# A change to a kernel

A Trainium2 kernel in raw Bass. Each change is traced through the code before it is run; then its result is given, and at the end why.

## The inputs

From the reference program:

~~~python
kernel_name = 'mk_recurrent_d2_jaxref_r8_3aef9d'
~~~

The reference program's inputs, by name, type and shape:

~~~text
L0_attn_hidden_states: float32 [8, 512, 128]
L0_attn_W_q: float32 [128, 128]
L0_attn_W_k: float32 [128, 128]
L0_attn_W_v: float32 [128, 128]
L0_attn_W_b: float32 [128, 4]
L0_attn_conv_w_q: float32 [128, 4]
L0_attn_conv_w_k: float32 [128, 4]
L0_attn_conv_w_v: float32 [128, 4]
L0_attn_fir_short_w: float32 [4, 32, 3]
L0_attn_fir_long_w: float32 [4, 32, 31]
L0_attn_W_fuse1: float32 [512, 256]
L0_attn_b_fuse1: float32 [256]
L0_attn_W_fuse2: float32 [256, 16]
L0_attn_b_fuse2: float32 [16]
L0_attn_others_log_tau: float32 [4]
L0_attn_norm_w: float32 [32]
L0_attn_W_o: float32 [128, 128]
L0_ffn_gate_w: float32 [128, 8]
L0_ffn_gate_b: float32 [8]
L0_ffn_w1: float32 [8, 128, 512]
L0_ffn_b1: float32 [8, 512]
L0_ffn_w2: float32 [8, 512, 128]
L0_ffn_b2: float32 [8, 128]
L0_ffn_ws1: float32 [128, 512]
L0_ffn_bs1: float32 [512]
L0_ffn_ws2: float32 [512, 128]
L0_ffn_bs2: float32 [128]
L1_attn_Wq: float32 [128, 128]
L1_attn_bq: float32 [128]
L1_attn_Wk: float32 [128, 128]
L1_attn_bk: float32 [128]
L1_ffn_bn_gamma: float32 [128]
L1_ffn_bn_beta: float32 [128]
L1_ffn_w_q: float32 [2048, 128]
L1_ffn_keys_p: float32 [8, 32, 2, 128]
L1_ffn_down: float32 [8192, 128]
L1_ffn_up: float32 [8192, 128]
~~~

## The kernel

This version passes the check below. Parts that the changes do not touch are left out, as marked.

~~~python
from contextlib import ExitStack
import numpy as np
import concourse.bass as bass
from concourse import mybir
F32 = mybir.dt.float32
U32 = mybir.dt.uint32
I32 = mybir.dt.int32
ALU = mybir.AluOpType
ACT = mybir.ActivationFunctionType
AX = mybir.AxisListType
NB, L, D = 8, 512, 128
TOK = NB * L
P = 128
TPB = L // P
NT = TOK // P
H, DK = 4, 32
C = 32
NCH = L // C
ITEMS = NB * NCH
PADV = 30
VW = PADV + L
E, HID = 8, 512
NX = E + 1
MB = HID // P
MT = 2
TT = MT * P
# ... lines 27 to 33 stand in the diff
EB = NE // P
EPS = 1e-5
MIN_FLOOR, MAX_FLOOR = 0.01, 0.1
CREDIT = 2
# ... lines 38 to 55 left out
O_ID, O_BLK, O_ONE, O_GRAM, O_LOC = 0, P, 2 * P, 3 * P, 3 * P + C
# ... lines 57 to 60 left out
SMALLS, SMALL = {}, 0
# ... lines 62 to 65 left out
def gated_two_layer_kernel(nc, a, out):
    ctx = ExitStack()
    with ctx:
        def sb(name, shape):
            return ctx.enter_context(nc.sbuf_tensor(name, shape, F32))
# ... lines 71 to 73 left out
        small = sb("small", [P, SMALL])
# ... lines 75 to 83 left out
        wf1 = sb("wf1", [P, 4, 2 * D])
        wf2 = sb("wf2", [P, 2, 16])
        gatew = sb("gatew", [P, E])
        bs2 = sb("bs2", [1, D])
        acc = sb("acc", [P, NT, D])
# ... lines 89 to 94 stand in the diff
        RK = sb("RK", [P, ITEMS * 2 * C])
        RV = sb("RV", [P, NB * VW])
        RF = sb("RF", [P, 2 * TOK])
        RW = sb("RW", [P, 2 * NX * HID])
        RH = sb("RH", [P, 2 * MB * L])
        RP = sb("RP", [P, H * 16 * 16])
        RT = sb("RT", [P, 2 * L])
        RS = sb("RS", [P, 3 * NB * C])
        beta_it = sb("beta_it", [P, H, C])
        gl = sb("gl", [P, NT, E])
        banks = ctx.enter_context(nc.psum_tensor("bank", [P, 8 * 512], F32))
        pb = [banks[:, i * 512:(i + 1) * 512] for i in range(8)]
        ident = con[:, O_ID:O_ID + P]
# ... lines 108 to 112 left out
        def col(name, n=None):
            o, w = SMALLS[name]
            return small[:, o:o + w] if n is None else small[:, o + n:o + n + 1]
        x_in = RA[:, :].rearrange("p (t d) -> p t d", d=D)
        att = RA[:, :].rearrange("p (h j i) -> p h j i", h=H, j=C)
        dT = RA[:, :].rearrange("p (b l) -> p b l", b=NB)
        kq = RK[:, :].rearrange("p (n s c) -> p n s c", s=2, c=C)
        vT = RV[:, :].rearrange("p (b l) -> p b l", b=NB)
        firs = RF[:, 0:TOK].rearrange("p (b l) -> p b l", b=NB)
        firl = RF[:, TOK:2 * TOK].rearrange("p (b l) -> p b l", b=NB)
        ws1 = RW[:, 0:HID]
        ws2 = RW[:, HID:2 * HID].rearrange("p (m d) -> p m d", m=MB)
        hS = RH[:, 0:MB * L].rearrange("p (m l) -> p m l", m=MB)
        xn = RW[:, 4096:8192].rearrange("p (t d) -> p t d", d=D)
        rc = RW[:, 8192:8192 + NROUTE]
        assert 8192 + NROUTE <= 2 * NX * HID
# ... lines 129 to 138 stand in the diff
        lv_d = nc.dram_tensor("lv_d", (P, ITEMS, 2, C), F32, kind="Internal").ap()
        xs_d = nc.dram_tensor("xs_d", (NTL * TT, D), F32, kind="Internal").ap()
        ys_d = nc.dram_tensor("ys_d", (NTL * TT, D), F32, kind="Internal").ap()
        s = {}
        def S(name):
            if name not in s:
                s[name] = sem(name)
            return s[name]
        block = ctx.enter_context(nc.Block())
        x_d = a["x"].rearrange("(b q p) d -> b p q d", p=P, q=TPB)
# ... lines 149 to 154 stand in the diff
                b = pair * 2
                for r in range(2):
# ... lines 157 to 180 left out
        cst = RA[:, 0:2 * NCH * 3 * C].rearrange("p (r n s c) -> p r n s c", r=2, n=NCH, s=3)
        blocks4 = blocks.rearrange("p (h c) -> p h c", h=H)
        vtok = vT[:, :, PADV:VW]
        tw = scal[:, 0:4 * NT].rearrange("p (n t) -> p n t", n=4)
        itau = scal[:, 4 * NT:4 * NT + H]
        SW = NB * P
        Wn = RW[:, 0:SW].rearrange("p (b c) -> p b c", b=NB)
        Kb = RW[:, SW:3 * SW].rearrange("p (r b c) -> p r b c", r=2, b=NB)
# ... lines 189 to 195 stand in the diff
        kq5 = RK[:, :].rearrange("p (b n s c) -> p b n s c", b=NB, n=NCH, s=2)
        zero = RS[:, 2 * NB * C:]
        hidT = RH[:, 0:4 * L].rearrange("p (r m l) -> p r m l", r=2, m=2)
        lg = RH[:, 4 * L:5 * L].rearrange("p (t h c) -> p t h c", t=NT, h=H)
# ... lines 200 to 209 left out
        rr = RW[:, 15 * L:16 * L]
        oN = RW[:, 16 * L:17 * L]
        xr = RW[:, 17 * L:18 * L].rearrange("p (q d) -> p q d", q=TPB)
        sgt = RP[:, 0:L].rearrange("p (q d) -> p q d", q=TPB)
# ... lines 214 to 221 stand in the diff
            with eng.Fori(1, NB // 2) as pair:
                for r in range(2):
# ... lines 224 to 235 stand in the diff
            for k in range(parts):
                dve.wait_ge(S(loaded[k]), 16)
                with dve.Fori(k * NB // parts, (k + 1) * NB // parts) as b:
# ... lines 239 to 245 left out
            dve.tensor_tensor(t0, me, mo, ALU.add).then_inc(S(v), 1)
            dve.tensor_tensor(t1, me, mo, ALU.subtract).then_inc(S(v), 1)
            dve.tensor_tensor(t2, se, so, ALU.add).then_inc(S(v), 1)
# ... lines 249 to 333 left out
        def tensor_layer1(pe):
# ... lines 335 to 418 left out
            def tile(b, q, r, where):
# ... lines 420 to 422 left out
                for h in range(PH):
# ... lines 424 to 426 left out
                    for e in range(EB):
                        mm = pe.matmul(pb[2 + e // 4][:, (e % 4) * P:(e % 4 + 1) * P],
                                       Z[:, h, e * P:(e + 1) * P],
                                       ident, start=(h == 0 and e % 4 == 0), stop=(h == PH - 1 and e % 4 == 3),
# ... lines 431 to 653 left out
        def _(sp):
# ... lines 655 to 662 left out
            for dst, src in ((wproj[:, 0, :], a["Wq"]), (wproj[:, 1, :], a["Wk"]), (wproj[:, 2, :], a["Wv"]),
# ... lines 664 to 667 left out
                sp.dma_start(dst, src).then_inc(S("ld_w"), 16)
            for dst, src in ((ws1, a["ws1"]), (ws2, a["ws2"].rearrange("(m p) d -> p m d", p=P)),
                             (rc, a["con"][:, NCONST:NCONST + NROUTE])):
                sp.dma_start(dst, src).then_inc(S("ld_w"), 16)
            sp.wait_ge(S("zeros"), 4)
            sp.dma_start(xs_d.rearrange("(p k r) d -> p k (r d)", p=P, r=6),
                         RS[:, 0:6 * D].unsqueeze(1).to_broadcast([P, NTL * TT // (6 * P), 6 * D])).then_inc(S("xs_zero"), 16)
            sp.wait_ge(S("beta_done"), NB + CREDIT)
# ... lines 676 to 723 stand in the diff
            lv_n = lv_d.rearrange("p (b n) s c -> p b n s c", b=NB)
            def chunk_in(n, r):
# ... lines 726 to 737 stand in the diff
                sp.wait_ge(S("x1_done"), b + 1)
                sp.dma_start(xr, x_d[bass.ds(b, 1)].squeeze(0)).then_inc(S("ld_xr"), 16)
            sync_layer1(sp)
        @block.gpsimd
        def _(pool):
            pool.memset(pads[:, 0, :, 0:3], 0.0).then_inc(S("zeros"), 1)
            pool.memset(pads[:, 1, :, 0:3], 0.0).then_inc(S("zeros"), 1)
            pool.memset(vT[:, :, 0:PADV], 0.0).then_inc(S("zeros"), 1)
            pool.memset(RS[:, :], 0.0).then_inc(S("zeros"), 1)
            pool.wait_ge(S("ld_const"), 80)
            pool.wait_ge(S("route"), ROUTED)
# ... lines 749 to 755 left out
            for b in range(NB):
                for q in range(TPB):
                    pool.wait_ge(S("nrm_done"), b + 1 + CREDIT)
                    pool.wait_ge(S("gram_mm"), b * TPB + (q + 1))
                    pool.tensor_tensor(
                        KX[:, q % 2].rearrange("p n (h c) -> p n h c", h=H),
                        kq[:, b * NCH + q * 4:b * NCH + q * 4 + 4, 0, :].unsqueeze(2).to_broadcast([P, 4, H, C]),
                        blocks4.unsqueeze(1).to_broadcast([P, 4, H, C]), ALU.mult).then_inc(S("kx_ready"), 1)
                    n = SCAT0 + 2 * (b * TPB + q)
                    for m in range(n, min(n + 2, 2 * NT)):
# ... lines 766 to 790 stand in the diff
            pool.memset(Gb[1], 0.0).then_inc(S("scan_zero"), 1)
            pool.memset(zero, 0.0).then_inc(S("scan_zero"), 1)
            def keys_spread(n):
                pool.wait_ge(S("sc_s"), n + 1)
                pool.tensor_tensor(
                    Kb[:, n % 2].rearrange("p b (h c) -> p b h c", h=H),
                    kq5[:, :, n:n + 1, 0, :].to_broadcast([P, NB, H, C]),
                    blocks4.unsqueeze(1).to_broadcast([P, NB, H, C]), ALU.mult).then_inc(S("sc_k"), 1)
            def gathers(n):
                if n >= 4:
                    pool.wait_ge(S("mixed"), 4 * (n - 3))
                for q in range(2):
                    for k in range(2):
# ... lines 804 to 817 stand in the diff
                pool.tensor_tensor(mC[:, 0], mC[:, 0], mC[:, 1], ALU.add).then_inc(S("fz_add"), 1)
                pool.tensor_tensor(mC[:, 2], mC[:, 2], mC[:, 3], ALU.add).then_inc(S("fz_add"), 1)
                pool.wait_ge(S("fz_add"), 3 * b + 2 + 3)
                pool.tensor_tensor(oT[:, r], mC[:, 0], mC[:, 2], ALU.add).then_inc(S("fz_add"), 1)
            with pool.Fori(0, NB // 2) as pair:
                b0 = pair * 2
# ... lines 824 to 827 left out
        def _(pe):
# ... lines 829 to 843 left out
            with pe.Fori(0, NB // 2) as pair:
                b0 = pair * 2
# ... lines 846 to 861 left out
            def norm(b, r, k):
                pe.matmul(pb[(7, 2)[k]][:, :], blocks, sq[:, r, k * L:(k + 1) * L], start=True,
# ... lines 864 to 870 stand in the diff
                                   start=True, stop=True)
                mm.then_inc(S("gram_mm"), 1)
            def hidden(b):
                for m in range(MB):
                    pe.wait_ge(S("ha_ready"), b * MB + (m + 1))
                    pe.matmul(pb[m % 2][:, :], ws1[:, m * P:(m + 1) * P], xT[:, seq(b)],
# ... lines 877 to 885 stand in the diff
                mm.then_inc(S("ya_mm"), 1)
            def body(b, r, conv_on, norm_on, products_on, experts_on):
                if products_on:
                    pe.wait_ge(S("gram_v"), b * TPB - TPB)
                if norm_on:
                    pe.wait_ge(S("nrm_rt"), b + 1)
# ... lines 892 to 902 left out
                if norm_on:
                    if isinstance(b, int) and b == 1:
                        pe.wait_ge(S("route"), 11)
                    pe.wait_ge(S("nrm_sq"), b)
                    norm(b - 1, 1 - r, 0)
# ... lines 908 to 977 stand in the diff
                        pe.wait_ge(S("sc_wn"), n + 2)
                        pe.wait_ge(S("sc_s4"), n + 1)
                    o = pb[6][:, b * C:(b + 1) * C]
                    pe.matmul(o, Gb[r][:, b, :], lv[:, r, b, 1, :], start=True, stop=False)
# ... lines 982 to 988 left out
                mm.then_inc(S("sc_s"), 1)
# ... lines 990 to 1010 stand in the diff
                pe.wait_ge(S("fh_ready"), 2 * b + (m + 1))
                srcs = [xT[:, seq(b)], firs[:, bass.ds(b, 1), :].squeeze(1), firl[:, bass.ds(b, 1), :].squeeze(1),
                        dT[:, bass.ds(b, 1), :].squeeze(1)]
# ... lines 1014 to 1059 left out
        def _(act):
# ... lines 1061 to 1064 left out
            act.sem_inc(S("nrm_rt"), CREDIT)
            act.sem_inc(S("gram_a"), CREDIT)
            act.sem_inc(S("ya_out"), CREDIT)
            act.sem_inc(S("sc_wn"), 1)
            act.sem_inc(S("sc_u4"), 1)
            act.sem_inc(S("sc_oe"), CREDIT)
# ... lines 1071 to 1076 left out
            with act.Fori(0, NB // 2) as pair:
                b0 = pair * 2
# ... lines 1079 to 1085 left out
            def gate_beta(b, r):
                act.wait_ge(S("gate_mm"), b + 1 + CREDIT)
                act.activation(beta_sb[:, seq(b)], pb[2 + r][0:H, :], ACT.Sigmoid).then_inc(S("beta_done"), 1)
# ... lines 1089 to 1091 left out
            def hidden(b):
                act.wait_ge(S("ya_mm"), b + 1)
                for m in range(MB):
                    act.wait_ge(S("ha_mm"), b * MB + (m + 1))
                    act.activation(hS[:, m, :], pb[m % 2][:, :], ACT.Gelu,
                                   bias=col("b1", E * MB + m)).then_inc(S("ha_ready"), 1)
# ... lines 1098 to 1104 stand in the diff
                for k in range(3):
                    act.wait_ge(S("conv_mm"), 3 * b + (k + 1))
                    op = act.activation(pads[:, r, k, 3:CW], pb[(2, 3, 6)[k]][:, :], ACT.Copy)
# ... lines 1108 to 1137 left out
            def body(b, r, conv_on, norm_on, products_on, experts_on):
# ... lines 1139 to 1149 left out
                if experts_on:
                    shared_back(b, r)
                if conv_on:
                    conv_out(b, r)
# ... lines 1154 to 1186 stand in the diff
                for k in range(2):
# ... lines 1188 to 1208 stand in the diff
            act.activation(itau, rows[:, 16:20], ACT.Exp, scale=-1.0).then_inc(S("itau"), 1)
            def fuse_gelu(b, r, m):
# ... lines 1211 to 1213 left out
                act.activation(hidT[:, r, m, :], pb[m][:, :], ACT.Gelu, bias=col("bf1", m)).then_inc(S("fh_ready"), 1)
            def exponentials(b):
                act.wait_ge(S("fg"), b * FG + 3)
                act.activation(others, others, ACT.Exp).then_inc(S("fg_e"), 1)
                act.activation(pval, lg[:, bass.ds(b * TPB, TPB), :, 3], ACT.Exp, scale=-1.0).then_inc(S("fg_e"), 1)
# ... lines 1219 to 1249 left out
        def _(dve):
# ... lines 1251 to 1253 left out
            dve.sem_inc(S("gram_v"), TPB)
            dve.sem_inc(S("v_turned"), TPB)
# ... lines 1256 to 1272 left out
            with dve.Fori(0, NB // 2) as pair:
                b0 = pair * 2
# ... lines 1275 to 1316 left out
            def taps(b, r):
                dve.wait_ge(S("conv_evac"), b + 1 + CREDIT)
                dve.wait_ge(S("silu_done"), b + 1)
                for k in range(4):
                    for c3 in range(3):
                        tap, src, dst = col("cw", c3 * 4 + k), pads[:, r, c3, k:k + L], cacc[:, r, c3, :]
# ... lines 1323 to 1328 left out
            def nrm_apply(b, r):
                dve.wait_ge(S("nrm_rt"), b + 1 + CREDIT)
# ... lines 1331 to 1334 left out
            def turn(b, r):
                dve.wait_ge(S(f"cst_out{r}"), 16 * b + (32 - 16 * r))
                dve.wait_ge(S("kv_in"), b + 1)
                dve.transpose(cst[:, r, :, 2, :], kv_in[r][:, 1]).then_inc(S("v_turned"), TPB)
                dve.wait_ge(S("gram_a"), b + 1)
                dve.transpose(kt[:, r], kv_in[r][:, 0]).then_inc(S("k_turned"), 1)
# ... lines 1341 to 1347 stand in the diff
            def route():
                dve.wait_ge(S("ld_w"), 192)
                for k in range(2):
                    dve.memset(run[k][:, 0:RZ, :], 0.0).then_inc(S("route"), 1)
# ... lines 1352 to 1363 left out
                dve.tensor_copy(run[1][:, RZ:, :], rank[:, 1]).then_inc(S("route"), 1)
                rt += 1
                dve.wait_ge(S("route"), rt)
                for k in range(5):
                    d = 1 << k
                    src, dst = run[1 - k % 2], run[k % 2]
                    dve.tensor_tensor(dst[:, RZ:, :], src[:, RZ:, :], src[:, RZ - d:RZ + NT - d, :], ALU.add).then_inc(S("route"), 1)
                    rt += 1
                    dve.wait_ge(S("route"), rt)
                dve.tensor_tensor(place, rank[:, 0], run[0][:, RZ:, :], ALU.add).then_inc(S("route"), 1)
                dve.tensor_tensor(over, cnt.unsqueeze(2).to_broadcast([P, E, NTH]), thr, ALU.is_gt).then_inc(S("route"), 1)
                dve.wait_ge(S("route"), rt + 2)
                dve.tensor_tensor(place, place, rank[:, 1], ALU.subtract).then_inc(S("route"), 1)
                dve.tensor_reduce(tiles_of, over, AX.X, ALU.add).then_inc(S("route"), 1)
                dve.wait_ge(S("route"), rt + 4)
                dve.tensor_tensor(under, tiles_of.unsqueeze(1).to_broadcast([P, E, E]), less, ALU.mult).then_inc(S("route"), 1)
                dve.wait_ge(S("route"), rt + 5)
                dve.tensor_reduce(first_tile, under, AX.X, ALU.add).then_inc(S("route"), 1)
                dve.wait_ge(S("route"), rt + 6)
                dve.tensor_tensor(end_tile, first_tile, tiles_of, ALU.add).then_inc(S("route"), 1)
                dve.tensor_scalar(first_row, first_tile, float(TT), None, ALU.mult).then_inc(S("route"), 1)
                dve.wait_ge(S("route"), rt + 8)
                dve.tensor_tensor(past, tile_no, end_tile.unsqueeze(1).to_broadcast([P, NTL, E]), ALU.is_ge).then_inc(S("route"), 1)
                dve.tensor_tensor(place, place, first_row.unsqueeze(1).to_broadcast([P, NT, E]), ALU.add).then_inc(S("route"), 1)
                dve.wait_ge(S("route"), rt + 10)
                dve.tensor_reduce(tile_of, past, AX.X, ALU.add).then_inc(S("route"), 1)
                dve.wait_ge(S("route"), rt + 11)
                dve.tensor_scalar(eid[:, :], tile_of, float(E - 1), None, ALU.min).then_inc(S("route"), 1)
# ... lines 1392 to 1398 left out
                    dve.tensor_reduce(spots[:, k], chosen, AX.X, ALU.add).then_inc(S("route"), 1)
                    rt += 2
                dve.wait_ge(S("route"), rt)
                dve.tensor_copy(slot[:, :], spots.rearrange("p k t -> p (k t)")).then_inc(S("route"), 1)
# ... lines 1403 to 1415 left out
            dve.tensor_scalar(m1, df, 1.0, None, ALU.add).then_inc(S("topk"), 1)
            dve.wait_ge(S("topk"), 12)
            dve.reciprocal(m1, m1).then_inc(S("topk"), 1)
            dve.wait_ge(S("topk"), 13)
# ... lines 1420 to 1449 stand in the diff
                return dve.tensor_tensor(dst.rearrange("p b (h c) -> p b h c", h=H),
                                         src.unsqueeze(2).to_broadcast([P, NB, H, C]),
                                         blocks4.unsqueeze(1).to_broadcast([P, NB, H, C]), ALU.mult)
            def add_taps(n, first, count):
                b, half = n % NB, n // NB
# ... lines 1455 to 1466 stand in the diff
                    for q in range(2):
                        t = 2 * n + q
                        if k == 1:
                            dve.wait_ge(S("mixed"), 4 * n + q + 1)
                        dve.scalar_tensor_tensor(acc[:, t, :], yg[:, n % 4, q, k, :], tw[:, k, t:t + 1], acc[:, t, :],
                                                 ALU.mult, ALU.add).then_inc(S("mixed"), 1)
            def step(n):
                if n > 0:
# ... lines 1475 to 1492 stand in the diff
                tiles = bass.ds(b * TPB, TPB)
                dve.wait_ge(S("fl_mm"), b + 1 + CREDIT)
                dve.tensor_tensor(lg[:, tiles].rearrange("p t h c -> p t (h c)"),
                                  pb[2][:, 0:64].rearrange("p (q n) -> p q n", q=TPB),
                                  rows[:, 0:16].unsqueeze(1).to_broadcast([P, TPB, 16]),
                                  ALU.add).then_inc(S("fl_done"), 1)
                dve.wait_ge(S("fl_done"), b + 2)
                dve.tensor_tensor(others, lg[:, tiles, :, 0:3],
                                  itau.unsqueeze(1).unsqueeze(3).to_broadcast(b3), ALU.mult).then_inc(S("fg"), 1)
# ... lines 1502 to 1567 left out
def kernel(**inputs):
# ... lines 1569 to 1573 left out
    small = np.concatenate([
# ... lines 1575 to 1598 left out
~~~

## The check

Each version is built for the chip and then run in the instruction-level simulator with its race detector on. The run must end, and the outputs must be finite and agree with the reference within bounds. A version can fail by a data race, a semaphore race, a deadlock, NaN or inf, wrong values, a read of memory that it has not written, or a refusal by the build. The simulator fills memory that was never written with NaN and refuses most reads of bytes that still belong to an earlier tile. The race detector takes semaphore waits and drains, with what follows from them, as order. Queue order serves between TensorE's matmuls and transposes, except in the row-tile case below; on another engine it does not order a compute instruction's write after an earlier compute instruction's read, whatever the distance. It also counts as data races, when nothing orders them, two engines on one PSUM bank and 32-partition quadrant, reads included; two matmuls from different row tiles of one tiling mode into one bank and quadrant; and two Pool instructions in which different Q7 cores both read or both write the same 16 partitions, the cores being counted from each operand's start partition. A wait on an engine's compute instruction covers its earlier compute instructions. Most reads of SBUF or PSUM bytes last written under another tensor's name are refused, padding included.

## Change 1, to the kernel above

~~~diff
--- before.py
+++ after.py
@@ -27,7 +27,8 @@
 NTL = (2 * TOK + E * (TT - 1)) // TT
 NTH = TOK // TT
 EWN = 4
-SCAT0 = 16
+SCAT0 = 24
+NTB = 23
 ROUTED = 25
 PH, NK, PK = 8, 32, 8
 NE = NK * NK
@@ -89,6 +90,7 @@
         bnc_t = sb("bnc", [P, 4])
         scal = sb("scal", [P, 4 * NT + H])
         eb1 = sb("eb1", [P, EWN, MB])
+        eb2_t = sb("eb2", [1, EWN * D])
         slot = ctx.enter_context(nc.sbuf_tensor("slot", [P, 2 * NT], U32))
         eid = ctx.enter_context(nc.sbuf_tensor("eid", [P, NTL], I32))
         RA = sb("RA", [P, NT * D])
@@ -129,10 +131,10 @@
         ew1 = RW[:, 4096:6144].rearrange("p (k n) -> p k n", k=EWN)
         ew2 = RW[:, 6144:8192].rearrange("p (k m d) -> p k m d", k=EWN, m=MB)
         hE = RH[:, 0:2048].rearrange("p (r m l) -> p r m l", r=2, m=MB)
-        xg = RH[:, 2048:2560].rearrange("p (r q d) -> p r q d", r=2, q=MT)
-        xgT = RH[:, 2560:3072].rearrange("p (r l) -> p r l", r=2)
-        yE = RH[:, 3072:3584].rearrange("p (r q d) -> p r q d", r=2, q=MT)
-        eb2 = RH[0:1, 3584:4096].rearrange("p (k d) -> p k d", k=EWN)
+        xg = RH[:, 2048:3072].rearrange("p (r q d) -> p r q d", r=EWN, q=MT)
+        xgT = RH[:, 3072:3584].rearrange("p (r l) -> p r l", r=2)
+        yE = RH[:, 3584:4096].rearrange("p (r q d) -> p r q d", r=2, q=MT)
+        eb2 = eb2_t[:, :].rearrange("p (k d) -> p k d", k=EWN)
         beta_d = nc.dram_tensor("beta_d", (H, ITEMS, C), F32, kind="Internal").ap()
         gram_d = nc.dram_tensor("gram_d", (ITEMS, H, C, C), F32, kind="Internal").ap()
         inv_d = nc.dram_tensor("inv_d", (ITEMS, H, C, C), F32, kind="Internal").ap()
@@ -149,6 +151,8 @@
         out_d = out.rearrange("(b q p) d -> b p q d", p=P, q=TPB)
         def seq(b, n=L):
             return bass.ds(b * n, n)
+        def h_slot(j):
+            return j % 2 if j < NTB else 0
         def staggered(eng, lead, follow):
             lead(0, 0)
             with eng.Fori(0, (NB - 2) // 2) as pair:
@@ -189,7 +193,7 @@
         Ub = RW[:, 3 * SW:4 * SW].rearrange("p (b c) -> p b c", b=NB)
         yg = RW[:, 4 * SW:6 * SW].rearrange("p (s q k d) -> p s q k d", s=4, q=2, k=2)
         Gb = [x.rearrange("p (b c) -> p b c", b=NB) for x in (RT[:, :], RW[:, 8 * SW:9 * SW])]
-        lv = RH[:, 0:4 * NB * C].rearrange("p (r b s c) -> p r b s c", r=2, b=NB, s=2)
+        lv = RH[:, 1024:2048].rearrange("p (r b s c) -> p r b s c", r=2, b=NB, s=2)
         Sb = RP[:, 0:SW].rearrange("p (b c) -> p b c", b=NB)
         U4 = RS[:, 0:NB * C].rearrange("p (b c) -> p b c", b=NB)
         S4 = RS[:, NB * C:2 * NB * C].rearrange("p (b c) -> p b c", b=NB)
@@ -214,8 +218,9 @@
         CONVC = 2 * 12
         ACCC = 2 * TPB
         FIRS = [("s", 0), ("l", 0), ("s", 1), ("l", 1), ("s", 2)] + [("l", k) for k in range(2, 31)]
-        FB = 7
+        FB = 13
         FA = len(FIRS) - FB * NCH // NB
+        EARLY = 3
         def over_stages(eng, body):
             body(0, 0, True, False, False, True)
             body(1, 1, True, True, False, True)
@@ -224,12 +229,29 @@
                     body(pair * 2 + r, r, True, True, True, True)
             body(NB, 0, False, True, True, False)
             body(NB + 1, 1, False, False, True, False)
-        def over_steps(eng, step):
-            with eng.Fori(0, NCH // 2 - 1) as pair:
-                for r in range(2):
-                    step(pair * 2 + r, r, False)
-            step(NCH - 2, 0, False)
-            step(NCH - 1, 1, True)
+        HP = 2
+        diag = RA[:, :].rearrange("p (h x) -> p h x", h=H)[:, :, 0:C * C:C + 1]
+        def substitute(eng, hs, done, prod_at, k0):
+            n_h = hs.stop - hs.start
+            rows_of = att[:, hs]
+            scale = beta_it[:, hs, :]
+            eng.tensor_tensor(rows_of, rows_of, scale.unsqueeze(2).to_broadcast([P, n_h, C, C]),
+                              ALU.mult).then_inc(done, 1)
+            for j in range(1, C - 1):
+                n = C - 1 - j
+                prod = prod_at[:, 0:n_h * j * n].rearrange("p (h k i) -> p h k i", h=n_h, k=j)
+                eng.wait_ge(done, k0 + 2 * j - 1)
+                eng.tensor_tensor(prod, rows_of[:, :, j, j + 1:C].unsqueeze(2).to_broadcast([P, n_h, j, n]),
+                                  rows_of[:, :, 0:j, j].unsqueeze(3).to_broadcast([P, n_h, j, n]),
+                                  ALU.mult).then_inc(done, 1)
+                eng.wait_ge(done, k0 + 2 * j)
+                eng.tensor_tensor(rows_of[:, :, 0:j, j + 1:C], rows_of[:, :, 0:j, j + 1:C], prod,
+                                  ALU.add).then_inc(done, 1)
+            eng.wait_ge(done, k0 + 2 * C - 3)
+            eng.tensor_scalar(diag[:, hs], diag[:, hs], 1.0, None, ALU.add).then_inc(done, 1)
+            eng.wait_ge(done, k0 + 2 * C - 2)
+            eng.tensor_tensor(rows_of, rows_of, scale.unsqueeze(3).to_broadcast([P, n_h, C, C]),
+                              ALU.mult).then_inc(S("inv_ready"), 1)
         def moments(dve, x, sems, loaded):
             v, var, std, done = sems
             parts = len(loaded)
@@ -676,48 +698,55 @@
             sp.dma_start(beta_d, beta_sb.rearrange("h (n c) -> h n c", c=C)).then_inc(S("beta_out"), 16)
             sp.wait_ge(S("beta_out"), 16)
             sp.dma_start(beta_it[:, :, :], beta_d.rearrange("h n c -> n h c")).then_inc(S("beta_in"), 16)
-            with sp.Fori(0, NB // 2) as pair:
-                b0 = pair * 2
-                for r in range(2):
-                    sp.wait_ge(S("gram_v"), (b0 + (r + 1)) * TPB + TPB)
-                    sp.wait_ge(S("v_turned"), (b0 + (r + 1)) * TPB + TPB)
-                    sp.dma_start(gram_d[bass.ds((b0 + r) * NCH, NCH)].rearrange("n h j i -> (h j) n i"),
-                                 cst[:, r, :, 0, :]).then_inc(S(f"cst_out{r}"), 16)
-                    sp.dma_start(lv_d[:, bass.ds((b0 + r) * NCH, NCH)], cst[:, r, :, 1:3, :]).then_inc(S(f"cst_out{r}"), 16)
             ex = {}
             def expert_of(j):
                 ex[j] = sp.value_load(eid[0:1, j:j + 1], min_val=0, max_val=E - 1)
             def weights_in(j):
                 n = bass.ds(ex[j], 1)
-                sp.dma_start(ew1[:, j % EWN, :], a["w1"][n].squeeze(0)).then_inc(S(f"ld_ew{j % EWN}"), 16)
-                sp.dma_start(ew2[:, j % EWN], a["w2"][n].squeeze(0).rearrange("(m p) d -> p m d", p=P)).then_inc(S(f"ld_ew{j % EWN}"), 16)
+                k = j % EWN
+                sp.dma_start(ew1[:, k, :], a["w1"][n].squeeze(0)).then_inc(S(f"ld_ew{k}"), 16)
+                sp.dma_start(ew2[:, k], a["w2"][n].squeeze(0).rearrange("(m p) d -> p m d", p=P)).then_inc(S(f"ld_ew{k}"), 16)
                 o = SMALLS["b1"][0]
-                sp.dma_start(eb1[:, j % EWN, :],
-                             a["small"][:, o:o + E * MB].rearrange("p (e m) -> p e m", e=E)[:, n].squeeze(1)).then_inc(S(f"ld_ew{j % EWN}"), 16)
-                sp.dma_start(eb2[:, j % EWN, :], a["b2"][n]).then_inc(S(f"ld_ew{j % EWN}"), 16)
+                sp.dma_start(eb1[:, k, :],
+                             a["small"][:, o:o + E * MB].rearrange("p (e m) -> p e m", e=E)[:, n].squeeze(1)).then_inc(S(f"ld_ew{k}"), 16)
+                sp.dma_start(eb2[:, k, :], a["b2"][n]).then_inc(S(f"ld_ew{k}"), 16)
             def rows_in(j):
-                sp.dma_start(xg[:, j % 2], xs_d[j * TT:(j + 1) * TT].rearrange("(q p) d -> p q d", p=P)).then_inc(S(f"ld_xg{j % 2}"), 16)
-            sp.wait_ge(S("route"), ROUTED)
-            sp.wait_ge(S("scattered"), 16 * 2 * NT)
-            for j in range(2):
-                rows_in(j)
-            for j in range(EWN):
-                expert_of(j)
-                weights_in(j)
+                sp.dma_start(xg[:, j % EWN], xs_d[j * TT:(j + 1) * TT].rearrange("(q p) d -> p q d", p=P)).then_inc(S(f"ld_xg{j % 2}"), 16)
+            def tile_next(j):
+                if j + EWN < NTL:
+                    sp.wait_ge(S("ye_mm"), j + 1)
+                    expert_of(j + EWN)
+                    weights_in(j + EWN)
+                if j + EWN < NTL:
+                    sp.wait_ge(S("xt_mm"), j + 1)
+                    sp.wait_ge(S(f"ld_xg{j % 2}"), 16 * ((j + 2) // 2 + 1))
+                    rows_in(j + EWN)
+                sp.wait_ge(S("ye_ready"), j + 1)
+                sp.dma_start(ys_d[j * TT:(j + 1) * TT].rearrange("(q p) d -> p q d", p=P), yE[:, j % 2]).then_inc(S(f"ys_out{j % 2}"), 16)
+            def chunk_out(b):
+                r = b % 2
+                sp.wait_ge(S("gram_v"), (b + 1) * TPB + TPB)
+                sp.wait_ge(S("v_turned"), (b + 1) * TPB + TPB)
+                sp.dma_start(gram_d[b * NCH:(b + 1) * NCH].rearrange("n h j i -> (h j) n i"),
+                             cst[:, r, :, 0, :]).then_inc(S(f"cst_out{r}"), 16)
+                sp.dma_start(lv_d[:, b * NCH:(b + 1) * NCH], cst[:, r, :, 1:3, :]).then_inc(S(f"cst_out{r}"), 16)
+            for b in range(NB):
+                if b == NB - 1:
+                    sp.wait_ge(S("route"), ROUTED)
+                    sp.wait_ge(S("scattered"), 16 * 2 * NT)
+                    for j in range(EWN):
+                        if j >= 2:
+                            sp.wait_ge(S(f"ld_xg{j % 2}"), 16)
+                        rows_in(j)
+                        expert_of(j)
+                        weights_in(j)
+                chunk_out(b)
             for r in range(2):
                 sp.wait_ge(S(f"cst_out{r}"), 16 * NB + 32)
             sp.wait_ge(S("k_turned"), NB + CREDIT)
             sp.dma_start(att[:, :, :, :], gram_d).then_inc(S("ld_att"), 16)
-            for j in range(NTL):
-                if j + 2 < NTL:
-                    sp.wait_ge(S("xt_mm"), j + 1)
-                    rows_in(j + 2)
-                if j + EWN < NTL:
-                    expert_of(j + EWN)
-                    sp.wait_ge(S("ye_mm"), j + 1)
-                    weights_in(j + EWN)
-                sp.wait_ge(S("ye_ready"), j + 1)
-                sp.dma_start(ys_d[j * TT:(j + 1) * TT].rearrange("(q p) d -> p q d", p=P), yE[:, j % 2]).then_inc(S(f"ys_out{j % 2}"), 16)
+            for j in range(NTB):
+                tile_next(j)
             sp.wait_ge(S("inv_out"), 16)
             sp.wait_ge(S("scan_zero"), 3)
             inv_n = inv_d.rearrange("(b n) h j i -> n h j b i", b=NB)
@@ -726,12 +755,16 @@
                 sp.wait_ge(S("sc_u"), n + 1)
                 for h in range(H):
                     sp.dma_start(Gb[r][h * C:(h + 1) * C, :, h * C:(h + 1) * C],
-                                 inv_n[bass.ds(n, 1), h].squeeze(0)).then_inc(S(f"ld_g{r}"), 16)
+                                 inv_n[n, h]).then_inc(S(f"ld_g{r}"), 16)
                 sp.wait_ge(S("sc_o"), n + 1)
-                sp.dma_start(lv[:, r], lv_n[:, :, bass.ds(n, 1)].squeeze(2)).then_inc(S(f"ld_lv{r}"), 16)
-            with sp.Fori(0, NCH // 2) as pair:
-                for r in range(2):
-                    chunk_in(pair * 2 + r, r)
+                sp.dma_start(lv[:, r], lv_n[:, :, n]).then_inc(S(f"ld_lv{r}"), 16)
+            chunk_in(0, 0)
+            chunk_in(1, 1)
+            for n in range(NCH):
+                if NTB + n < NTL:
+                    tile_next(NTB + n)
+                if n + 2 < NCH:
+                    chunk_in(n + 2, n % 2)
             sp.wait_ge(S("sc_o"), NCH + CREDIT)
             sp.wait_ge(S("mixed"), 2 * NT)
             with sp.Fori(0, NB) as b:
@@ -766,25 +799,8 @@
                         scatter(m)
             pool.wait_ge(S("ld_att"), 16)
             pool.wait_ge(S("beta_in"), 16)
-            pool.tensor_tensor(att, att, beta_it[:, :, :].unsqueeze(2).to_broadcast([P, H, C, C]),
-                               ALU.mult).then_inc(S("subst"), 1)
-            for j in range(1, C - 1):
-                n = C - 1 - j
-                prod = RP[:, 0:H * j * n].rearrange("p (h k i) -> p h k i", h=H, k=j)
-                pool.wait_ge(S("subst"), 2 * j - 1)
-                pool.tensor_tensor(prod, att[:, :, j, j + 1:C].unsqueeze(2).to_broadcast([P, H, j, n]),
-                                   att[:, :, 0:j, j].unsqueeze(3).to_broadcast([P, H, j, n]),
-                                   ALU.mult).then_inc(S("subst"), 1)
-                pool.wait_ge(S("subst"), 2 * j)
-                pool.tensor_tensor(att[:, :, 0:j, j + 1:C], att[:, :, 0:j, j + 1:C], prod,
-                                   ALU.add).then_inc(S("subst"), 1)
-            pool.wait_ge(S("subst"), 2 * C - 3)
-            diag = RA[:, :].rearrange("p (h x) -> p h x", h=H)[:, :, 0:C * C:C + 1]
-            pool.tensor_scalar(diag, diag, 1.0, None, ALU.add).then_inc(S("subst"), 1)
-            pool.wait_ge(S("subst"), 2 * C - 2)
-            pool.tensor_tensor(att, att, beta_it[:, :, :].unsqueeze(3).to_broadcast([P, H, C, C]),
-                               ALU.mult).then_inc(S("inv_ready"), 1)
-            pool.wait_ge(S("inv_ready"), 1)
+            substitute(pool, slice(0, HP), S("subst"), RP[:, 0:HP * 256], 0)
+            pool.wait_ge(S("inv_ready"), 2)
             pool.dma_start(inv_d, att[:, :, :, :]).then_inc(S("inv_out"), 16)
             pool.wait_ge(S("gram_a"), NB + CREDIT)
             pool.memset(Gb[0], 0.0).then_inc(S("scan_zero"), 1)
@@ -804,14 +820,12 @@
                         col_ = k * NT + 2 * n + q
                         pool.indirect_dma_start(yg[:, n % 4, q, k, :], None, ys_d,
                                                 bass.IndirectOffsetOnAxis(ap=slot[:, col_:col_ + 1], axis=0)).then_inc(S(f"y_back{n % 4}"), 16)
-            keys_spread(0)
-            keys_spread(1)
+            for n in range(NCH):
+                keys_spread(n)
             pool.wait_ge(S("ys_out0"), 16 * ((NTL + 1) // 2))
             pool.wait_ge(S("ys_out1"), 16 * (NTL // 2))
             for n in range(NCH):
                 gathers(n)
-                if n + 2 < NCH:
-                    keys_spread(n + 2)
             def fuse_sum(b, r):
                 pool.wait_ge(S("fz_mul"), 4 * (b + 1) + 1)
                 pool.wait_ge(S("fz_n"), b + 1)
@@ -864,7 +878,9 @@
                           stop=True).then_inc(S("nrm_half"), 1)
             def products(b, r, q):
                 pe.wait_ge(S("kx_ready"), b * TPB + (q + 1))
-                bank = pb[(3, 6, 7, 2)[q]][:, 0:8 * C].rearrange("p (n c) -> p n c", n=4)
+                bank = pb[(3, 6, 5, 3)[q]][:, 0:8 * C].rearrange("p (n c) -> p n c", n=4)
+                if q == 3:
+                    pe.wait_ge(S("gram_v"), b * TPB + (1 + TPB))
                 for i in range(4):
                     mm = pe.matmul(bank[:, i, 0:2 * C], KX[:, q % 2, i, :],
                                    kq[:, bass.ds(b * NCH + (q * 4 + i), 1), :, :].rearrange("p n s c -> p (n s c)"),
@@ -877,9 +893,9 @@
                               start=True, stop=True).then_inc(S("ha_mm"), 1)
             def shared_out(b, r):
                 pe.wait_ge(S("ha_ready"), b * MB + (MB + 2))
-                pe.wait_ge(S("ya_out"), b + 1)
+                pe.wait_ge(S("ya_out"), b + CREDIT)
                 for q in range(TPB):
-                    y = pb[4 + r][:, q * P:(q + 1) * P]
+                    y = pb[4][:, q * P:(q + 1) * P]
                     pe.matmul(y, ones[0:1, :], bs2[:, :], start=True, stop=False)
                     for m in range(MB):
                         mm = pe.matmul(y, hS[:, m, q * P:(q + 1) * P], ws2[:, m, :], start=False, stop=(m == MB - 1))
@@ -908,70 +924,72 @@
                     if conv_on:
                         pe.wait_ge(S("conv_evac"), b + 1 + CREDIT)
                     norm(b - 1, 1 - r, 1)
-                if experts_on:
-                    shared_out(b, r)
                 if products_on:
                     if conv_on:
                         pe.wait_ge(S("conv_evac"), b + 1 + CREDIT)
-                    products(b - 2, r, 0)
-                    products(b - 2, r, 1)
-                    pe.wait_ge(S("nrm_rt"), b + (0 if norm_on else -1) + CREDIT)
-                    products(b - 2, r, 2)
-                    products(b - 2, r, 3)
+                    for q in range(TPB):
+                        products(b - 2, r, q)
+                if experts_on:
+                    shared_out(b, r)
             over_stages(pe, body)
             pe.wait_ge(S("gram_v"), NB * TPB + TPB)
             pe.wait_ge(S("ha_ready"), NB * MB + 2)
             pe.wait_ge(S("ya_out"), NB + CREDIT)
-            def rows_turn(j):
+            def rows_turn(j, bank):
                 pe.wait_ge(S(f"ld_xg{j % 2}"), 16 * (j // 2 + 1))
-                if j >= 2:
-                    pe.wait_ge(S("xt_ready"), j - 1)
+                if j >= 1:
+                    pe.wait_ge(S("xt_ready"), j)
+                    if j >= NTB:
+                        pe.wait_ge(S("ye_ready"), j)
                 for q in range(MT):
-                    mm = pe.transpose(pb[6 + j % 2][:, q * P:(q + 1) * P], xg[:, j % 2, q, :], ident)
+                    mm = pe.transpose(bank[:, q * P:(q + 1) * P], xg[:, j % EWN, q, :], ident)
                 mm.then_inc(S("xt_mm"), 1)
-            def tile_hidden(j):
+            def tile_hidden(j, b0):
                 pe.wait_ge(S(f"ld_ew{j % EWN}"), 64 * (j // EWN + 1))
                 pe.wait_ge(S("xt_ready"), j + 1)
                 for m in range(MB):
-                    if j >= 2:
-                        pe.wait_ge(S("he_ready"), (j - 2) * MB + 2 * (m // 2) + 2)
-                    pe.matmul(pb[2 * (j % 2) + m // 2][:, (m % 2) * TT:(m % 2 + 1) * TT],
+                    if j >= 1:
+                        ahead = 2 if j < NTB else 1
+                        if j >= ahead:
+                            pe.wait_ge(S("he_ready"), (j - ahead) * MB + 2 * (m // 2) + 2)
+                    pe.matmul(pb[b0 + m // 2][:, (m % 2) * TT:(m % 2 + 1) * TT],
                               ew1[:, j % EWN, m * P:(m + 1) * P], xgT[:, j % 2, :],
                               start=True, stop=True).then_inc(S("he_mm"), 1)
-            def tile_out(j):
+            def tile_out(j, bank):
                 pe.wait_ge(S("he_ready"), (j + 1) * MB)
-                if j >= 2:
-                    pe.wait_ge(S("ye_ready"), j - 1)
+                if j >= 1:
+                    pe.wait_ge(S("ye_ready"), j)
                 for q in range(MT):
-                    y = pb[4 + j % 2][:, q * P:(q + 1) * P]
+                    y = bank[:, q * P:(q + 1) * P]
                     pe.matmul(y, ones[0:1, :], eb2[:, j % EWN, :], start=True, stop=False)
                     for m in range(MB):
-                        mm = pe.matmul(y, hE[:, j % 2, m, q * P:(q + 1) * P], ew2[:, j % EWN, m, :],
+                        mm = pe.matmul(y, hE[:, h_slot(j), m, q * P:(q + 1) * P], ew2[:, j % EWN, m, :],
                                        start=False, stop=(m == MB - 1))
                 mm.then_inc(S("ye_mm"), 1)
-            rows_turn(0)
-            for j in range(NTL):
-                if j + 1 < NTL:
-                    rows_turn(j + 1)
-                tile_hidden(j)
+            rows_turn(0, pb[6])
+            for j in range(NTB):
+                if j + 1 < NTB:
+                    rows_turn(j + 1, pb[6])
+                tile_hidden(j, 2 * (j % 2))
                 if j > 0:
-                    tile_out(j - 1)
-            tile_out(NTL - 1)
-            pe.wait_ge(S("he_ready"), MB * NTL)
-            pe.wait_ge(S("xt_ready"), NTL)
-            pe.wait_ge(S("ye_ready"), NTL)
+                    tile_out(j - 1, pb[4])
+            tile_out(NTB - 1, pb[4])
+            pe.wait_ge(S("he_ready"), MB * NTB)
+            pe.wait_ge(S("xt_ready"), NTB)
+            pe.wait_ge(S("ye_ready"), NTB)
             pe.wait_ge(S("scan_zero"), 3)
+            pe.wait_ge(S("fir"), FA * NB)
             pe.matmul(pb[7][:, 0:NB * C], blocks, zero, start=True, stop=False, skip_group_check=True)
             def step_w(n, r):
                 pe.wait_ge(S("sc_k"), n + 1)
-                pe.wait_ge(S(f"ld_g{r}"), n * 32 + (64 - 32 * r))
+                pe.wait_ge(S(f"ld_g{r}"), 64 * (n // 2 + 1))
                 pe.wait_ge(S("sc_wn"), n + 1)
                 for b in range(NB):
                     mm = pe.matmul(pb[2 + b // 4][:, (b % 4) * P:(b % 4 + 1) * P], Kb[:, r, b, :], Gb[r][:, b, :],
                                    start=True, stop=True)
                 mm.then_inc(S("sc_w"), 1)
             def step_u(n, r):
-                pe.wait_ge(S(f"ld_lv{r}"), n * 8 + (16 - 8 * r))
+                pe.wait_ge(S(f"ld_lv{r}"), 16 * (n // 2 + 1))
                 pe.wait_ge(S("sc_u4"), n + 1)
                 for b in range(NB):
                     if b == 0:
@@ -990,21 +1008,27 @@
             def step_o(n, r):
                 pe.wait_ge(S("sc_ub"), n + 2)
                 pe.wait_ge(S("sc_sb"), n + 1)
-                pe.wait_ge(S("sc_oe"), n + 1)
+                pe.wait_ge(S("sc_oe"), n + CREDIT)
                 for b in range(NB):
-                    o = pb[4 + r][:, b * C:(b + 1) * C]
-                    pe.matmul(o, Sb[:, b, :], kq5[:, b, bass.ds(n, 1), 1, :].rearrange("p n c -> p (n c)"),
+                    o = pb[4][:, b * C:(b + 1) * C]
+                    pe.matmul(o, Sb[:, b, :], kq5[:, b, n, 1, :],
                               start=True, stop=False)
                     mm = pe.matmul(o, Ub[:, b, :], lv[:, r, b, 0, :], start=False, stop=True)
                 mm.then_inc(S("sc_o"), 1)
-            def step(n, r, final_step):
+            step_w(0, 0)
+            for n in range(NCH):
+                r, j = n % 2, NTB + n
+                if j < NTL:
+                    rows_turn(j, pb[5])
                 step_u(n, r)
-                if not final_step:
+                if j < NTL:
+                    tile_hidden(j, 0)
+                if n + 1 < NCH:
                     step_w(n + 1, 1 - r)
                 step_s(n, r)
+                if j < NTL:
+                    tile_out(j, pb[5])
                 step_o(n, r)
-            step_w(0, 0)
-            over_steps(pe, step)
             pe.wait_ge(S("sc_oe"), NCH + CREDIT)
             pe.wait_ge(S("mixed"), 2 * NT)
             def fuse_hidden(b, m):
@@ -1098,7 +1122,7 @@
             def shared_back(b, r):
                 act.wait_ge(S("ya_mm"), b + 2)
                 act.wait_ge(S("beta_out"), 16)
-                act.activation(acc[:, bass.ds(b * TPB, TPB), :].rearrange("p q d -> p (q d)"), pb[4 + r][:, :],
+                act.activation(acc[:, bass.ds(b * TPB, TPB), :].rearrange("p q d -> p (q d)"), pb[4][:, :],
                                ACT.Copy).then_inc(S("ya_out"), 1)
             def conv_in(b, r):
                 act.wait_ge(S("conv_tap"), 12 * (b + 1))
@@ -1154,33 +1178,35 @@
                 if products_on:
                     keys_back(b - 2, r)
             over_stages(act, body)
-            def rows_back(j):
+            def rows_back(j, bank):
                 act.wait_ge(S("xt_mm"), j + 1)
                 if j >= 2:
                     act.wait_ge(S("he_mm"), (j - 1) * MB)
-                act.activation(xgT[:, j % 2, :], pb[6 + j % 2][:, 0:TT], ACT.Copy).then_inc(S("xt_ready"), 1)
-            def tile_hidden(j):
-                if j >= 2:
+                act.activation(xgT[:, j % 2, :], bank[:, 0:TT], ACT.Copy).then_inc(S("xt_ready"), 1)
+            def tile_hidden(j, b0):
+                if j >= NTB:
+                    act.wait_ge(S("ye_mm"), j)
+                elif j >= 2:
                     act.wait_ge(S("ye_mm"), j - 1)
                 for m in range(MB):
                     act.wait_ge(S("he_mm"), j * MB + 2 * (m // 2) + 2)
-                    act.activation(hE[:, j % 2, m, :], pb[2 * (j % 2) + m // 2][:, (m % 2) * TT:(m % 2 + 1) * TT],
+                    act.activation(hE[:, h_slot(j), m, :], pb[b0 + m // 2][:, (m % 2) * TT:(m % 2 + 1) * TT],
                                    ACT.Gelu, bias=eb1[:, j % EWN, m:m + 1]).then_inc(S("he_ready"), 1)
-            def tile_back(j):
+            def tile_back(j, bank):
                 act.wait_ge(S("ye_mm"), j + 1)
                 if j >= 2:
                     act.wait_ge(S(f"ys_out{j % 2}"), 16 * (j // 2))
-                act.activation(yE[:, j % 2].rearrange("p q d -> p (q d)"), pb[4 + j % 2][:, 0:TT],
+                act.activation(yE[:, j % 2].rearrange("p q d -> p (q d)"), bank[:, 0:TT],
                                ACT.Copy).then_inc(S("ye_ready"), 1)
             act.wait_ge(S("ya_mm"), NB + 1)
-            rows_back(0)
-            for j in range(NTL):
-                if j + 1 < NTL:
-                    rows_back(j + 1)
-                tile_hidden(j)
+            rows_back(0, pb[6])
+            for j in range(NTB):
+                if j + 1 < NTB:
+                    rows_back(j + 1, pb[6])
+                tile_hidden(j, 2 * (j % 2))
                 if j > 0:
-                    tile_back(j - 1)
-            tile_back(NTL - 1)
+                    tile_back(j - 1, pb[4])
+            tile_back(NTB - 1, pb[4])
             def weights_back(n):
                 act.wait_ge(S("sc_w"), n + 1)
                 act.wait_ge(S("sc_u"), n + CREDIT)
@@ -1188,21 +1214,27 @@
                     op = act.activation(Wn[:, 4 * k:4 * k + 4, :].rearrange("p b c -> p (b c)"), pb[2 + k][:, :],
                                         ACT.Copy, scale=-1.0)
                 op.then_inc(S("sc_wn"), 1)
-            def step(n, r, final_step):
+            weights_back(0)
+            for n in range(NCH):
+                j = NTB + n
+                if j < NTL:
+                    rows_back(j, pb[5])
                 act.wait_ge(S("sc_u"), n + 1 + CREDIT)
                 act.wait_ge(S("sc_s"), n + CREDIT)
                 act.wait_ge(S("sc_ub"), n + 1)
                 act.activation(U4.rearrange("p b c -> p (b c)"), pb[6][:, 0:NB * C], ACT.Copy).then_inc(S("sc_u4"), 1)
-                if not final_step:
+                if j < NTL:
+                    tile_hidden(j, 0)
+                if n + 1 < NCH:
                     weights_back(n + 1)
                 act.wait_ge(S("sc_s"), n + 1 + CREDIT)
                 act.wait_ge(S("sc_sb"), n + 1)
                 act.activation(S4.rearrange("p b c -> p (b c)"), pb[7][:, 0:NB * C], ACT.Copy).then_inc(S("sc_s4"), 1)
+                if j < NTL:
+                    tile_back(j, pb[5])
                 act.wait_ge(S("sc_o"), n + 1 + CREDIT)
-                act.activation(dT[:, :, bass.ds(n * C, C)], pb[4 + r][:, 0:NB * C].rearrange("p (b c) -> p b c", b=NB),
+                act.activation(dT[:, :, n * C:(n + 1) * C], pb[4][:, 0:NB * C].rearrange("p (b c) -> p b c", b=NB),
                                ACT.Copy).then_inc(S("sc_oe"), 1)
-            weights_back(0)
-            over_steps(act, step)
             act.wait_ge(S("mixed"), 2 * NT)
             act.activation(acc[:, :, :], acc[:, :, :], ACT.Silu).then_inc(S("g_ready"), 1)
             act.wait_ge(S("sc_sb"), NCH)
@@ -1341,7 +1373,7 @@
             def mask_products(b, r):
                 for q in range(TPB):
                     dve.wait_ge(S("gram_mm"), b * TPB + (q + 1 + CREDIT))
-                    bank = pb[(3, 6, 7, 2)[q]][:, 0:8 * C].rearrange("p (n c) -> p n c", n=4)
+                    bank = pb[(3, 6, 5, 3)[q]][:, 0:8 * C].rearrange("p (n c) -> p n c", n=4)
                     dve.tensor_tensor(cst[:, r, q * 4:q * 4 + 4, 0:2, :].rearrange("p n s c -> p n (s c)"),
                                       bank[:, :, 0:2 * C], masks.unsqueeze(1).to_broadcast([P, 4, 2 * C]),
                                       ALU.mult).then_inc(S("gram_v"), 1)
@@ -1420,30 +1452,33 @@
             dve.tensor_tensor(m2, df, m1, ALU.mult).then_inc(S("topk"), 1)
             dve.wait_ge(S("silu_done"), NB + CREDIT)
             dve.wait_ge(S("conv_tap"), 12 * NB + CONVC)
-            with dve.Fori(0, NB) as b:
-                done = 0
+            dve.wait_ge(S("gram_mm"), (NB + 1) * TPB)
+            dve.wait_ge(S("nrm_rt"), NB + CREDIT)
+            def early_taps(b):
                 at = {}
-                def filters(n):
-                    nonlocal done
-                    for _ in range(n):
-                        if done == FA:
-                            return
-                        kind, k = FIRS[done]
-                        dst = (firs if kind == "s" else firl)[:, bass.ds(b, 1), :].squeeze(1)
-                        off = PADV - 2 + k if kind == "s" else k
-                        src = vT[:, bass.ds(b, 1), off:off + L].squeeze(1)
-                        tap = col("fs" if kind == "s" else "fl", k)
-                        if k == 0:
-                            op = dve.tensor_scalar(dst, src, tap, None, ALU.mult)
-                        else:
-                            dve.wait_ge(S("fir"), b * FA + (at[kind] + 1))
-                            op = dve.scalar_tensor_tensor(dst, src, tap, dst, ALU.mult, ALU.add)
-                        op.then_inc(S("fir"), 1)
-                        at[kind] = done
-                        done += 1
-                filters(FA)
-                assert done == FA
-            dve.wait_ge(S("inv_ready"), 1)
+                for done in range(FA):
+                    kind, k = FIRS[done]
+                    final_tap = kind not in [x[0] for x in FIRS[done + 1:FA]]
+                    part = pb[5 if kind == "s" else 7][:, :]
+                    dst = (firs if kind == "s" else firl)[:, b, :] if final_tap else part
+                    off = PADV - 2 + k if kind == "s" else k
+                    src = vT[:, b, off:off + L]
+                    tap = col("fs" if kind == "s" else "fl", k)
+                    if k == 0:
+                        op = dve.tensor_scalar(dst, src, tap, None, ALU.mult)
+                    else:
+                        dve.wait_ge(S("fir"), b * FA + (at[kind] + 1))
+                        op = dve.scalar_tensor_tensor(dst, src, tap, part, ALU.mult, ALU.add)
+                    op.then_inc(S("fir"), 1)
+                    at[kind] = done
+            for b in range(EARLY):
+                early_taps(b)
+            dve.wait_ge(S("ld_att"), 16)
+            dve.wait_ge(S("beta_in"), 16)
+            substitute(dve, slice(HP, H), S("subst_v"), RT[:, 0:(H - HP) * 256], 0)
+            for b in range(EARLY, NB):
+                early_taps(b)
+            dve.wait_ge(S("inv_ready"), 2)
             dve.memset(S4, 0.0).then_inc(S("sc_s4"), 1)
             dve.memset(Sb, 0.0).then_inc(S("sc_sb"), 1)
             def spread(dst, src):
@@ -1455,12 +1490,12 @@
                 dst = firl[:, b, :]
                 for j in range(first, first + count):
                     if j > 0:
-                        dve.wait_ge(S("firb"), n * FB + j)
+                        dve.wait_ge(S("fir"), FA * NB + n * FB + j)
                     elif half:
-                        dve.wait_ge(S("firb"), (n - NB + 1) * FB)
+                        dve.wait_ge(S("fir"), FA * NB + (n - NB + 1) * FB)
                     k = FIRS[FA + half * FB + j][1]
                     dve.scalar_tensor_tensor(dst, vT[:, b, k:k + L], col("fl", k), dst,
-                                             ALU.mult, ALU.add).then_inc(S("firb"), 1)
+                                             ALU.mult, ALU.add).then_inc(S("fir"), 1)
             def mix(n):
                 dve.wait_ge(S(f"y_back{n % 4}"), 64 * (n // 4 + 1))
                 for k in range(2):
@@ -1475,18 +1510,17 @@
                     dve.wait_ge(S("sc_s4"), n + 1)
                     dve.wait_ge(S("sc_o"), n + CREDIT)
                     spread(Sb, S4).then_inc(S("sc_sb"), 1)
-                add_taps(n, 0, 3)
+                add_taps(n, 0, 4)
                 dve.wait_ge(S("sc_u4"), n + 2)
                 spread(Ub, U4).then_inc(S("sc_ub"), 1)
-                add_taps(n, 3, FB - 3)
-                if n > 0:
-                    mix(n - 1)
+                add_taps(n, 4, FB - 4)
             dve.wait_ge(S("fir"), FA * NB)
             dve.wait_ge(S("topk"), 14)
             dve.wait_ge(S("ya_out"), NB + CREDIT)
             for n in range(NCH):
                 step(n)
-            mix(NCH - 1)
+            for n in range(NCH):
+                mix(n)
             paths = [firs, firl, dT, vtok]
             b3 = [P, TPB, H, 3]
             def gate_logits(b):
~~~

### Trace

1. Hunks in order.
- SCAT0 goes 16→24 and NTB=23 is new; `eb2_t` is a new [1, 512] SBUF tensor.
- RH is recut: xg 2048:3072 (4 slots), xgT 3072:3584, yE 3584:4096.
- `h_slot` is new; lv moves to RH 1024:2048.
- FB goes 7→13, EARLY=3, and `substitute` splits heads between Pool and DVE.
- SP: chunk stores become a Python loop, tile and weight loads start earlier, and 16 tiles interleave with the scan.
- Pool: half the substitution; all `keys_spread` run before the gathers.
- PE: products move to banks 3, 6, 5, 3 and shared_out to bank 4; 16 tiles run inside the scan on banks 0, 1 and 5.
- ACT mirrors PE.
- DVE: mask banks follow. New waits on `gram_mm` and `nrm_rt` precede `early_taps`, which accumulates in pb[5] and pb[7]. It also takes half the substitution, and mixing moves to the end.

2. Sizes. TOK=4096 and TT=256, so NTL=(8192+2040)//256=39. NTB+NCH=23+16=39, so scan step n carries tile 23+n and the last is 38. RH holds 2·4·512=4096 columns, and yE ends at 4096. FIRS has 5+29=34 entries; FA=34−13·16/8=8. `eb2_t` adds 2 KiB per partition; other sizes are left out, so no total can be formed.

3. Does lv at RH 1024:2048 collide with hE slot 1? `chunk_in(0, 0)` is issued after `tile_next(22)`, which waits `ye_ready` ≥ 23. Tile 21 was the last slot 1 user and its output is finished by then. From tile 23 on, `h_slot` gives 0. The overlap closes. Slot 0 is reused by tile j only after ACT waits `ye_mm` ≥ j, so tile j−1 has been consumed.

4. SP against PE in the scan. PE step n needs xg of tile 23+n, loaded by `tile_next(19+n)`. For n=0 that is tile_next(19), before the scan; for n=15, tile_next(34), which is NTB+11. `chunk_in(n+2)` waits `sc_o` ≥ n+3, which with the scan's credit of two is step_o(n), and `step_w(n+2)` sits in iteration n+1. No cycle shows here. The gathers wait 20 and 19 tile stores, and yg (RW 4096:6144) covers ew1 only after those, so that overlap closes too. `mix` after all steps lets gathers 4 and later wait on `mixed` without holding the scan, since every `keys_spread` now precedes the gathers.

5. Bank 5 shared by transposes and tile output. `rows_turn(j)` for j ≥ 23 waits `ye_ready` ≥ j; `tile_out(j)` waits `he_ready` ≥ 4(j+1), which follows ACT's rows_back(j). Both ACT readers of the bank are covered. Before the scan PE waits `fir` ≥ FA·NB=64, after the taps in banks 5 and 7.

6. Products on bank 3 twice. For q=3 PE waits `gram_v` ≥ 4b+5. `gram_v` starts at TPB=4, so that is the mask of q=0 of the same b, and the reuse closes.

7. Now the new DVE waits. `dve.wait_ge(S("nrm_rt"), NB + CREDIT)` needs 10, and ACT starts it with CREDIT=2; eight norms would give 10. `dve.wait_ge(S("gram_mm"), (NB + 1) * TPB)` needs 36. Can `gram_mm` reach 36?

8. Increments of `gram_mm`. `products` ends with one `mm.then_inc(S("gram_mm"), 1)`, outside the loop over i. It runs for b−2 = 0..7 and q = 0..3: over_stages enables products on stages 2..7, 8 and 9, so 32 calls. Unlike `gram_v`, whose `dve.sem_inc(S("gram_v"), TPB)` is printed, the starting credit of `gram_mm` is in omitted lines. It must be found from its other users.

9. Bounding the credit c.
- Pool before KX number t=4b+q waits `gram_mm` ≥ t+1 and writes slot t%2. The slot is free when product t−2 is done, a count of t−1+c. At t=2 the wait is 3: with c=2 product 0 must be finished, while with c=3 or 4 the start value already meets it and KX slot 0 is overwritten under PE's read.
- DVE's mask for t waits t+1+CREDIT=t+3. It reads product t's bank, so it needs t+1+c; with c above 2 it would read before the matmul.
- With c=1 the last mask, t=31, would wait for 34 when only 33 could arrive.
The passing version therefore has c=2, and that wait of 34 by the last mask is exactly the final total 32+2.

10. Does the change add an increment? The PE hunk from `over_stages(pe, body)` through the tiles to the scan contains none on `gram_mm`, and `products` keeps its single one. Any extra hidden increment between products would have broken the exact counts of step 9 in the passing version. The expression looks like `gram_v`'s total, NB·TPB+TPB=36, which is right for a credit of 4 and two too high for this semaphore. DVE stops at 34 of 36.

11. What follows. DVE never issues `early_taps`, so `fir` stays at 0. DVE's `substitute` never runs, so `inv_ready` reaches only 1. Pool then stays at `pool.wait_ge(S("inv_ready"), 2)`. PE, after its 23 tiles, waits `fir` ≥ 64 for ever. SP waits `inv_out`. No engine can raise `gram_mm` afterwards, so the run cannot end.

12. Past that wait, is there another fault? With FA=8 each b issues s0, l0, s1, l1, s2, l2, l3, l4. The last, l4, reads pb[7] as `part` and writes firl. The next b's s0 and l0 have k=0 and no wait, and l0 writes pb[7]. Queue order on DVE does not order that write after the earlier read for the detector, so this would be a data race. It is behind the wait of step 7 and not reached. The split substitution touches separate heads of att and scratch RP against RT, with its own semaphore per engine, so it adds nothing earlier.

13. Forecast: the first failure met is the wait for 36 on a semaphore that ends at 34, on every schedule, so the run hangs. The pb[7] reuse between batches would come next, as a data race, should the omitted lines give `gram_mm` a higher total.

Verdict before the run: it deadlocks (chance of passing: 4 in 100).

### Result

The version deadlocked.

~~~text
DeadlockException: Deadlock detected!
simulate(): machine quiescent with 5 timeline(s) still parked — deadlock:
  The program has branches, so an instruction said to be still to come may never run.
  Core 0: DVE is stuck at I-10907 (EventSemaphore, just before kernel.py:1468): gram_mm (Sem144) is 34 and must be >= 36. Everything found on this core that adds to it has run; PE I-3125 (Matmult, kernel.py:885) is the last in program order.
  Core 0: ACT is stuck at I-8410 (EventSemaphore, just before kernel.py:1214): sc_w (Sem188) is 0 and must be >= 1. PE I-3733 (Matmult, kernel.py:988) would add 1, but comes 10 instructions after I-3721, where PE is stuck; 15 more instructions would add to it.
  Core 0: PL is stuck at I-1974 (DMACopy, kernel.py:804): inv_ready (Sem147) is 1 and must be >= 2. DVE I-11076 (TensorTensor, kernel.py:253) would add 1, but comes 88 instructions after I-10907, where DVE is stuck.
  Core 0: PE is stuck at I-3721 (EventSemaphore, just before kernel.py:982): scan_zero (Sem131) is 0 and must be >= 3. PL I-1976 (Memset, kernel.py:806) would add 1, but comes 1 instruction after I-1974, where PL is stuck; 2 more instructions would add to it.
  Core 0: SP is stuck at I-992 (EventSemaphore, just before kernel.py:757): inv_out (Sem130) is 0 and must be >= 16. PL I-1974 (DMACopy, kernel.py:804) would add 16, but PL is stuck at it.
~~~

## Trying a fix

Steps 7 to 10 found it: DVE parks before line 1468 with `gram_mm` at 34 against 36. The value belongs to `gram_v`, whose 36 follows the last mask. Waiting on that orders both PE's writes and the masks' own reads of bank 5; step 12's bank 7 reuse needs its wait too.

~~~diff
--- before.py
+++ after.py
@@ -1453,7 +1453,9 @@
             dve.wait_ge(S("silu_done"), NB + CREDIT)
             dve.wait_ge(S("conv_tap"), 12 * NB + CONVC)
-            dve.wait_ge(S("gram_mm"), (NB + 1) * TPB)
+            dve.wait_ge(S("gram_v"), (NB + 1) * TPB)
             dve.wait_ge(S("nrm_rt"), NB + CREDIT)
             def early_taps(b):
+                if b > 0:
+                    dve.wait_ge(S("fir"), b * FA)
                 at = {}
                 for done in range(FA):
@@ -1476,4 +1478,5 @@
             dve.wait_ge(S("ld_att"), 16)
             dve.wait_ge(S("beta_in"), 16)
+            dve.wait_ge(S("gram_a"), NB + CREDIT)
             substitute(dve, slice(HP, H), S("subst_v"), RT[:, 0:(H - HP) * 256], 0)
             for b in range(EARLY, NB):
~~~

`gram_v` reaches 4+32=36, and `fir` reaches 8b before batch b, so both DVE waits end. RT likely holds `kt`, which ACT reads until `gram_a` is 10; Pool already waits for that before clearing RT, so DVE's scratch now does too. ACT passed its stages while DVE was parked, so this wait cannot block. The scan with its interleaved tiles has not run yet, and left-out users of RH, RT or banks 5 and 7 could still race. Chance of passing: 77 in 100.

The patched version passed the check.

The run confirms that 36 is reachable on `gram_v` and that the deadlock is gone; the patched version was not run on a chip. The patch cures the fault but adds more order than shown to be needed. The `gram_a` wait rests on a guess at left-out lines, that RT holds `kt`, and makes DVE's half of the substitution wait for ACT.

## Why change 1 failed

A wait for a count above the semaphore's final total is never met. This rule is arithmetic from the code and the message; before the change DVE waited here for the ends of `silu_done` and `conv_tap`, but not on `gram_mm`. The reuse of `part` is another hazard, which no run reported: the taps used to accumulate in rows of `firs` and `firl` separate for each b. A chip would hang too; the Trainium skill's page "Debugging Trainium Hangs" names unsatisfiable semaphore waits as a cause.

The trace in hindsight. The forecast was right. Steps 7 to 10 decided it, and step 9 derived the left-out starting value of 2 from the printed waits of Pool and DVE.

Step 11 is false at "PE, after its 23 tiles, waits `fir` ≥ 64 for ever": PE stops one wait earlier, at `pe.wait_ge(S("scan_zero"), 3)`, with the value 0. The rest of that chain agrees with the message.

Step 12 named a second hazard, the write of `pb[7]` by the next batch's l0 after the l4 read, which the failing run did not reach. In the patched version `dve.wait_ge(S("fir"), b * FA)` at the head of each batch after the first orders that write.

To carry over. When a change adds a wait for the end of a phase, add up the semaphore's own starting credit and every increment; a total that fits a neighbouring semaphore with another credit may never be reached.
